# A change to a kernel

A Trainium2 kernel in raw Bass. Each change is traced through the code before it is run; then its result is given, and at the end why.

## The inputs

From the reference program:

~~~python
kernel_name = 'mk_conv_preact_d2_conv_nchw128_r2_985831'
~~~

The reference program's inputs, by name, type and shape:

~~~text
x: float32 [16, 64, 64, 64]
L0_conv_w_in: float32 [128, 64]
L0_conv_b_in: float32 [128]
L0_conv_kg_w1: float32 [128, 128]
L0_conv_kg_b1: float32 [128]
L0_conv_kg_w2: float32 [1152, 128]
L0_conv_kg_b2: float32 [1152]
L0_conv_w_out: float32 [64, 128]
L0_conv_b_out: float32 [64]
L1_conv_w_off: float32 [18, 64, 3, 3]
L1_conv_b_off: float32 [18]
L1_conv_w_mask: float32 [9, 64, 3, 3]
L1_conv_b_mask: float32 [9]
L1_conv_w_def: float32 [64, 64, 3, 3]
L1_conv_w_1x1: float32 [64, 91, 1, 1]
L1_conv_b_1x1: float32 [64]
L1_conv_bn_gamma: float32 [64]
L1_conv_bn_beta: float32 [64]
L1_conv_bn_mean: float32 [64]
L1_conv_bn_var: float32 [64]
~~~

## The kernel

This version passes the check below. Parts that the changes do not touch are left out, as marked.

~~~python
from contextlib import ExitStack
import concourse.bass as bass
from concourse import mybir
F32 = mybir.dt.float32
I32 = mybir.dt.int32
ALU = mybir.AluOpType
ACT = mybir.ActivationFunctionType
B, C, H, W = 16, 64, 64, 64
HID = 2 * C
PIX = H * W
KK = 9
CH = 512
NCH = PIX // CH
# ... lines 14 to 17 left out
TR = H + 1
REC = 2 * C
OM = 41
MROW = 32
EPS = 1e-5
PE_TAPS = 6
CONV_STEPS = KK - PE_TAPS
KERNEL_STEPS = 8
CONV_SUMS = KK * NCH // 2
PAIRS = KK // 2
GROUPS = PAIRS + 1
COPIES = GROUPS + 1
PXC = 2 * KK + KK
GRID_X, GRID_Y = OM, OM + 1
CROW = OM + 2
HATS0 = (3, 4, 7)
HATS = (0, 1, 2, 3, 4, 7)
HG = 7
# ... lines 36 to 58 stand in the diff
PLAN_HAT = ((1, "hat_rows"), (1, "hat_up 0"), (3, "hat_up 1"), (4, "hat_post 0"), (5, "hat_out 0"), (5, "hat_up 2"), (6, "hat_post 1"),
            (7, "hat_out 1"), (7, "hat_up 3"), (8, "hat_post 2"), (KK, "hat_post 3"))
PLAN_NEXT_HAT = ((1, "hat_y"), (3, "hat_part"), (4, "hat_x"), (6, "hat_mask"), (8, "hat_weigh"), (KK, "hat_select"))
def has_hat(q):
    return q < B * NCH and q % NCH in (HATS if q >= NCH else HATS0)
def hats_before(q):
    return sum(has_hat(i) for i in range(q))
def taps_before(q):
    return q * KK - hats_before(q)
def groups_of(q):
    return PAIRS if has_hat(q) else GROUPS
def groups_before(q):
    return q * GROUPS - hats_before(q)
def copies_before(q):
    return q * COPIES - 2 * hats_before(q)
# ... lines 74 to 85 stand in the diff
    return isinstance(n, int) and n == 0
def group(b, g, plan, sample, steps):
    done = 0
    for units, step in plan:
# ... lines 90 to 98 stand in the diff
MEAN, VAR, POOL, UNITS, KERN = 400, 401, 402, 403, 404
MATH_STEPS = 17
IDX_STEP = 11
THROTTLE = {0: 1, 2: 2, 4: 3, 6: 4, 7: 5}
REC_SLOT = 16 * NCH // 2
LAST = (TR * PW - PIX) // 2
FIRST_ROWS = 16
FIRST_GROUPS = ((0, 1), (1, 1), (2, 2), (4, 2), (6, 2))
BY_DVE = (1, 3, 4, 5, 6, 7)
FIRST_SUMS = 2 * KK + (NCH - 2) * CONV_STEPS
REC0 = 1 + len(BY_DVE)
ACT_COPIES = tuple(sum(c not in BY_DVE for c in range(n + 1)) for n in range(NCH))
def build(nc, ins, out):
    table = nc.dram_tensor("patch_table", (2 * TR, PW, REC), F32).ap()
    table_rows = table.rearrange("r x d -> (r x) d")
    x = ins["x"].rearrange("b c h w -> b c (h w)")
    y = out.rearrange("b c h w -> b c (h w)")
    with ExitStack() as ctx:
# ... lines 117 to 156 left out
        xb = sb("xb", [128, 2, PIX])
# ... lines 158 to 172 left out
        stat1 = sb("stat1", [128, NCH, 6])
# ... lines 174 to 204 left out
        yo_ps = ps("yo_ps")
# ... lines 206 to 220 left out
        clip, mished = sem("clip"), sem("mished")
        exp_done, ln_done, tanh_done = sem("exp_done"), sem("ln_done"), sem("tanh_done")
        yo_mm, x1_done, st_done = sem("yo_mm"), sem("x1_done"), sem("st_done")
# ... lines 224 to 229 left out
        px_mm, px_done = sem("px_mm"), sem("px_done")
# ... lines 231 to 236 left out
        hat_chosen, hat_lines, hat_mm, hat_scaled = sem("hat_chosen"), sem("hat_lines"), sem("hat_mm"), sem("hat_scaled")
# ... lines 238 to 257 left out
        def span(c):
            return bass.ds(c * CH, CH)
# ... lines 260 to 274 left out
        def inner(buf, lo, hi, r0, c0):
            return buf[lo:hi, bass.ds(r0, ROWS), c0:c0 + W]
        block = ctx.enter_context(nc.Block())
        @block.sync
        def _(sp):
# ... lines 280 to 283 left out
            def load_x(n, h):
                if not is_first(n):
                    sp.wait_ge(x_in[h], n * 16)
                sp.dma_start(xb[C * h:C * h + C, n % 2, :], x[n, :, :] if isinstance(n, int) else x[bass.ds(n, 1), :, :].rearrange("o c p -> (o c) p")).then_inc(x_in[h], 16)
            def store_last(n):
                sp.wait_ge(last_rec, n + 1)
                dst = table_rows[bass.ds((n % 2) * (TR * PW) + PIX, 2 * LAST), :].rearrange("(t p) d -> p t d", p=LAST)
                sp.dma_start(dst, rec_l.rearrange("p (t d) -> p t d", t=2)).then_inc(last_out, 16)
            def store_chunk(n, c):
                sp.wait_ge(rec_done, n * NCH + (c + 2))
                dst = table_rows[bass.ds((n % 2) * (TR * PW) + c * CH, CH), :].rearrange("(p t) d -> p (t d)", t=TILES)
# ... lines 295 to 302 left out
            def load_hat_image(n):
# ... lines 304 to 308 left out
                for r in range(2 * HI):
                    i, upper = r // 2, r % 2
                    t = HT if r < 2 * HI - 1 else 1
                    row = n % 2 * TR + HG * r
                    src = table[row:row + 2 * t - 1:2, 1:1 + W, :].rearrange("t x d -> x t d")
                    sp.dma_start(hat_image[C * upper:C * upper + C, n % 2, i, 0:t, :], src).then_inc(hat_in, 16)
            def store_out(b, g):
                sp.wait_ge(oc_done, b * NCH + g + 2)
                dst = y[b, :, span(g)] if isinstance(b, int) else y[bass.ds(b, 1), :, span(g)].rearrange("o c p -> (o c) p")
                sp.dma_start(dst, oc[:, :]).then_inc(oc_out, 16)
            sp.dma_start(xb[C:, 0, 0:PIX // 2], x[0, :, 0:PIX // 2]).then_inc(x_first, 16)
            sp.dma_start(xb[C:, 0, PIX // 2:], x[0, :, PIX // 2:]).then_inc(x_in[1], 16)
# ... lines 321 to 372 left out
        def _(pool):
# ... lines 374 to 378 left out
            def image(b):
# ... lines 380 to 382 left out
                for two in range(0, NCH // 2):
                    for i in range(2):
                        q = b * NCH + two * 2 + i
                        pool.wait_ge(ixu_done, q + 1)
                        for k in range(KK - 1 if has_hat(q) else KK):
                            if k in THROTTLE and q > 0:
                                pool.wait_ge(tap_mm, GROUPS + groups_before(q - 1) + min(THROTTLE[k], groups_of(q - 1)))
                            for t in range(TILES):
                                pool.indirect_dma_start(gat[:, k, t * 2 * REC:(t + 1) * 2 * REC], None, table_rows,
                                                        bass.IndirectOffsetOnAxis(ixu[:, i, k, t:t + 1], 0)).then_inc(gathered[k], 16)
# ... lines 393 to 395 left out
        def _(pe):
# ... lines 397 to 401 left out
            def warm_up(columns, times):
                for _ in range(times):
                    pe.matmul(z_ps[:, 0:columns], xb[C:, 0, 0:128], xb[C:, 0, 0:columns], start=True, stop=True)
            def x_mean(n):
                pe.wait_ge(kernel_dve, n * KERNEL_STEPS + 1)
                if n > 1:
                    pe.wait_ge(rec_done, n * NCH + 1)
                pe.matmul(steps_ps(n)[:, MEAN:MEAN + 1], pair2[C:, :], aggr0[C:, 0:1], start=True, stop=True).then_inc(kernel_pe, 1)
            def x_var(n):
                pe.wait_ge(kernel_dve, n * KERNEL_STEPS + 4)
                pe.matmul(steps_ps(n)[:, VAR:VAR + 1], pair2[C:, :], sq0[C:, :], start=True, stop=True).then_inc(kernel_pe, 1)
            def x_norm(n):
                pe.wait_ge(kernel_dve, n * KERNEL_STEPS + 6)
                pe.matmul(steps_ps(n)[:, POOL:POOL + 1], w_in[C:, :], dev0[C:, :], start=True, stop=True).then_inc(kernel_pe, 1)
            def hidden_units(n):
                pe.wait_ge(kernel_act, n * 3 + 2)
                pe.matmul(steps_ps(n)[:, UNITS:UNITS + 1], kg_w1[:, :], pooled[:, :], start=True, stop=True).then_inc(kernel_pe, 1)
            def kernels(n):
                pe.wait_ge(kernel_act, n * 3 + 3)
                for k in range(KK):
                    m = pe.matmul(steps_ps(n)[:, KERN + k:KERN + k + 1], kg_w2[:, k, :], hcx[:, :], start=True, stop=True)
                m.then_inc(kernel_pe, 1)
            def banks_free(n):
                pe.wait_ge(x1_done, n * NCH + 1)
                pe.wait_ge(rec_done, n * NCH + 1)
                pe.wait_ge(px_done, n * NCH + 1)
            def hidden(n, s):
                if s == 0 and n == 1:
                    pe.wait_ge(set_dve, 1)
                elif s == 0 and n > 1:
# ... lines 432 to 439 left out
            def taps(s, j):
                if s == 1 and j == 0:
                    pe.wait_ge(xh_done, NCH + 2)
                if s == 3:
                    pe.wait_ge(mished, j + 1)
# ... lines 445 to 448 left out
            def project(n, s, buf=0):
                for j in range(2):
                    q = n * NCH + s * 2 + j
                    pe.wait_ge(mished, q + 1)
                    if n == 0 and s > 0:
                        pe.wait_ge(x1_done, s * 2 + 1)
                    pe.matmul(project_ps(n, j)[:, :], w_out[:, :], mish[buf][:, j, :], start=True, stop=True).then_inc(yo_mm, 1)
            def group_mean(n):
                pe.wait_ge(gn_dve, n * GN_STEPS + 1)
                pe.matmul(stat_ps(n)[:, 0:1], pair2[:, :], aggr1[:, 0:1], start=True, stop=True).then_inc(gn_pe, 1)
            def group_var(n):
                pe.wait_ge(gn_dve, n * GN_STEPS + 4)
                pe.matmul(stat_ps(n)[:, 1:2], pair2[:, :], sq1[:, :], start=True, stop=True).then_inc(gn_pe, 1)
            def last_row(n):
                pe.wait_ge(np_done, n * 2 + 2)
                for t in range(2):
                    m = pe.transpose(row_ps(n)[0:LAST, (t + 1) * REC:(t + 2) * REC], np_runs[:, PIX + t * LAST:PIX + (t + 1) * LAST], ident[:, :])
                m.then_inc(last_mm, 1)
            def to_table(n, c):
                q = n * NCH + c
                if c == 0:
                    pe.wait_ge(last_rec, n + 1)
                pe.wait_ge(rec_done, q + 1)
                for t in range(TILES):
                    m = pe.transpose(tr_ps[:, t * 128:(t + 1) * 128], np_runs[:, c * CH + t:(c + 1) * CH:TILES], ident[:, :])
                m.then_inc(tr_mm, 1)
            def first_table(c):
# ... lines 476 to 481 left out
                elif c - 2 in BY_DVE:
# ... lines 483 to 489 left out
            def first_offsets(c):
                pe.wait_ge(om_act, c + 2)
                offsets(0, c, 1)
# ... lines 493 to 498 left out
                    for j in range(2):
                        m = pe.matmul(om_ps[C * j:C * j + OM, :], w_om[:, i, :], inner(np1, 0, 128, (s * 2 + j) * ROWS + 2 * (i // 3), i % 3),
                                      start=(i == 0), stop=(i == 5))
                m.then_inc(om_mm, 2)
            def offsets(n, c, j, lo=0, hi=6):
                for i in range(lo, hi):
                    m = pe.matmul((om_ps, yo_ps)[j][0:OM, :], w_om[:, i, :], inner(np1, 0, 128, c * ROWS + 2 * (i // 3), i % 3),
                                  start=(i == 0), stop=(i == 5))
                if hi == 6:
                    m.then_inc(om_mm, 1)
            def pixels_of(n, tile, t, last):
                rows = slice(side(n), side(n) + OM)
                m = pe.matmul(pixel_ps(n)[:, t * PXC:(t + 1) * PXC], cat[rows, tile * 128:(tile + 1) * 128], to_px[rows, :], start=True, stop=True)
                if last:
                    m.then_inc(px_mm, last_tiles[t])
            ups, after_px = [0], []
# ... lines 515 to 520 stand in the diff
                    after_px.append(n * NCH + s * 2 + 3)
                for t in range(2 * TILES):
                    pixels_of(n, s * 2 * TILES + t, t, t == 2 * TILES - 1)
            def first_pixels(n, c):
                if c == 0:
                    pe.wait_ge(last_rec, n + 1)
                pe.wait_ge(om_done, n * NCH + c + 1)
                pe.wait_ge(px_done, n * NCH + c + 1)
                for t in range(TILES):
                    pixels_of(n, c * TILES + t, t, t == TILES - 1)
            def transposes(q, p):
                pe.wait_ge(summed, KK + taps_before(q) + min(2 * p + 2, KK))
                pe.wait_ge(tap_done, copies_before(q) + p + 2)
                for t in range(TILES if p < PAIRS else TILES // 2):
                    m = pe.transpose(tap_ps[0][:, t * 128:(t + 1) * 128], pairs[:, p, t, :] if p < PAIRS else single[:, t, :], ident[:, :])
                m.then_inc(tap_mm, 1)
# ... lines 537 to 540 left out
            def product(q, p):
                pe.wait_ge(tap_done, copies_before(q) + p + 3)
                if p == 0:
                    rows = slice(side(q // NCH), side(q // NCH) + OM)
                    to_z(w_cat[rows, :], cat[rows, span(q % NCH)], start=True)
# ... lines 546 to 568 left out
            def hat_y(q):
                h = hats_before(q)
                rows = slice(side(q // NCH), side(q // NCH) + CROW)
                if h == 0:
                    pe.wait_ge(hat_consts, ALL_HAT)
                else:
                    pe.wait_ge(hat_chosen, HI * h)
                pe.wait_ge(px_done, (q // NCH + 1) * NCH + 1)
                pe.matmul(hat_rows_ps[:, :], hat_sel[rows, 0, :], cat[rows, span(q % NCH)], start=True, stop=True).then_inc(hat_spread, 1)
            def hat_x(q):
                h = hats_before(q)
                rows = slice(side(q // NCH), side(q // NCH) + CROW)
                pe.wait_ge(hat_parted, h + 1)
                pe.matmul(hat_rows_ps[:, :], hat_sel[rows, 1, :], cat[rows, span(q % NCH)], start=True, stop=True).then_inc(hat_spread, 1)
            def hat_mask(q):
                h = hats_before(q)
                rows = slice(side(q // NCH), side(q // NCH) + CROW)
                pe.wait_ge(hat_act, 4 * h + 3)
                pe.matmul(hat_rows_ps[:, :], hat_sel[rows, 2, :], cat[rows, span(q % NCH)], start=True, stop=True).then_inc(hat_spread, 1)
            def hat_up(q, t):
# ... lines 589 to 597 left out
                if t % 2 == 0:
                    if after_px:
                        pe.wait_ge(px_done, after_px.pop())
# ... lines 601 to 610 left out
            x_mean(0)
            warm_up(128, 1)
            x_var(0)
            warm_up(128, 1)
            hidden(0, 0)
            x_norm(0)
            hidden(0, 1)
            hidden_units(0)
            kernels(0)
# ... lines 620 to 623 left out
            for s in range(1, NCH // 2):
                for j in range(2):
                    taps(s, j)
                if s > 1:
                    project(0, s - 2, s % 2)
            project(0, 2, 0)
            x_mean(1)
# ... lines 631 to 634 left out
            project(0, NCH // 2 - 1, 1)
            x_var(1)
            x_norm(1)
            group_mean(0)
            group_var(0)
            hidden_units(1)
            first_table(0)
            first_table(1)
            offsets(0, 0, 0, 0, 3)
            first_table(2)
            first_table(3)
            offsets(0, 0, 0, 3, 6)
            first_table(4)
            first_table(5)
            last_row(0)
            first_table(6)
            first_table(7)
            first_pixels(0, 0)
            kernels(1)
            pe.wait_ge(rec_done, ACT_COPIES[NCH - 1] + REC0)
            pe.wait_ge(rec_dve, len(BY_DVE))
            for s in range(NCH // 2):
                hidden(1, s)
# ... lines 658 to 682 stand in the diff
                image(b, True, True)
            image(B - 2, True, False)
            image(B - 1, False, False)
        @block.scalar
        def _(act):
            act.sem_inc(xh_done, 2)
            act.sem_inc(px_done, 1)
            act.sem_inc(tap_done, 2)
            act.sem_inc(zs_done, 1)
            act.sem_inc(rec_done, REC0)
            act.sem_inc(om_act, 2)
            act.wait_ge(weights_in, ALL_WEIGHTS)
            act.wait_ge(consts_set, 3)
            act.activation(bn_tmp[:, :], bn_var, ACT.Sqrt, bias=eps_c[:, :]).then_inc(set_act, 1)
            def x_var(n):
                act.wait_ge(kernel_pe, n * 5 + 2)
                act.activation(std0[:, :], steps_ps(n)[:, VAR:VAR + 1], ACT.Sqrt, bias=eps_c[:, :]).then_inc(kernel_act, 1)
            def x_norm(n):
                act.wait_ge(kernel_pe, n * 5 + 3)
                act.activation(pooled[:, :], steps_ps(n)[:, POOL:POOL + 1], ACT.Identity, bias=b_in).then_inc(kernel_act, 1)
            def hidden_units(n):
                act.wait_ge(kernel_pe, n * 5 + 4)
                act.activation(hcx[:, :], steps_ps(n)[:, UNITS:UNITS + 1], ACT.Relu, bias=kg_b1).then_inc(kernel_act, 1)
            def hidden(n, s):
# ... lines 707 to 711 left out
                if n > 1:
                    if s == 0:
                        act.wait_ge(kernel_dve, n * KERNEL_STEPS + 7)
                    for j in range(2):
                        act.wait_ge(xh_mm, n * NCH + s * 2 + (j + 1))
                        act.activation(n0[C:, j, :], xb[C:, n % 2, span(s * 2 + j)], ACT.Identity, bias=mr0[C:, 2:3],
# ... lines 718 to 722 left out
            def exp(n, s, buf=0):
# ... lines 724 to 737 left out
            def ln(n, s, buf=0):
# ... lines 739 to 746 left out
            def tanh(n, s, buf=0):
# ... lines 748 to 755 left out
            def group_var(n):
                act.wait_ge(gn_pe, n * 2 + 2)
                act.activation(std1[:, :], stat_ps(n)[:, 1:2], ACT.Sqrt, bias=eps_c[:, :]).then_inc(gn_act, 1)
            def normalise(n):
                act.wait_ge(gn_dve, n * GN_STEPS + 6)
                for r0, r1, done in ((0, FIRST_ROWS, np_first), (FIRST_ROWS, H, np_done)) if n == 0 else ((0, H, np_done),):
                    act.activation(np1[C:, r0:r1, 1:1 + W], xb[C:, n % 2, r0 * W:r1 * W].rearrange("p (r w) -> p r w", w=W),
                                   ACT.Identity, bias=nmean1[C:, :], scale=rinv1[C:, :]).then_inc(done, 1)
                if n > 0:
                    act.activation(np1[0:C, 1:1 + H, 1:1 + W], xb[0:C, n % 2, :].rearrange("p (r w) -> p r w", w=W),
                                   ACT.Identity, bias=nmean1[0:C, :], scale=rinv1[0:C, :]).then_inc(np_done, 1)
            def last_row(n):
                act.wait_ge(last_mm, n + 1)
                act.wait_ge(last_out, n * 16 + 16)
                act.wait_ge(rec_out[1], n * (NCH // 2) * 16 + 16)
                act.activation(rec_l.rearrange("p (t c h) -> p t h c", t=2, h=2),
                               row_ps(n)[0:LAST, REC:3 * REC].rearrange("p (t h c) -> p t h c", t=2, h=2), ACT.Copy).then_inc(last_rec, 1)
            def to_table(n, c):
                act.wait_ge(tr_mm, n * NCH + (c + 3))
                if c == 0:
                    act.wait_ge(last_out, n * 16 + 32)
                else:
                    act.wait_ge(rec_out[(c - 1) % 2], (n * (NCH // 2) + (c - 1) // 2) * 16 + 32)
                act.activation(rec[:, :, :].rearrange("p t (c h) -> p t h c", h=2),
                               tr_ps[:, :].rearrange("p (t h c) -> p t h c", t=TILES, h=2), ACT.Copy).then_inc(rec_done, 1)
# ... lines 781 to 784 left out
            def offsets_two(n, s):
                for j in range(2):
                    offsets(n, s * 2 + j, j)
            def offsets(n, c, j):
# ... lines 789 to 792 left out
                offs = cat[side(n):side(n) + MROW, span(c)]
                mask = cat[side(n) + MROW:side(n) + OM, span(c)]
# ... lines 795 to 798 left out
            def to_pixels(n, s):
                q0 = n * NCH + s * 2
                act.wait_ge(px_mm, q0 + 4)
                act.activation(px[:, bass.ds(s * (2 * TILES), 2 * TILES), :],
                               pixel_ps(n)[:, 0:2 * TILES * PXC].rearrange("p (t o) -> p t o", o=PXC), ACT.Copy).then_inc(px_done, 2)
            def first_pixels(n, c):
                q = n * NCH + c
                act.wait_ge(px_mm, q + 3)
                act.activation(px[:, c * TILES:(c + 1) * TILES, :], xh_ps[:, 0:TILES * PXC].rearrange("p (t o) -> p t o", o=PXC), ACT.Copy).then_inc(px_done, 1)
            def indices(q):
                act.activation(ixu[:, bass.ds(q % 2, 1), :, :].rearrange("p o k t -> p (o k t)"),
                               idx[:, bass.ds(q % NCH, 1), :, :].rearrange("p o k t -> p (o k t)"), ACT.Copy).then_inc(ixu_done, 1)
# ... lines 811 to 813 left out
            def next_indices(n):
                act.wait_ge(math, n * 2 * MATH_STEPS + IDX_STEP)
                indices(n * NCH)
            def sample(b, g, lo=0, hi=KK, within=True):
                q = b * NCH + g
                if within and lo == 0 and q > 0:
                    for i, (g0, _) in enumerate(FIRST_GROUPS):
# ... lines 821 to 842 left out
            def hat_rows(q):
# ... lines 844 to 852 left out
            def hat_y(q):
                h = hats_before(q)
                if h == 0:
                    act.wait_ge(hat_consts, ALL_HAT)
                act.wait_ge(hat_spread, 3 * h + 1)
                act.activation(hat_g[:, :], hat_rows_ps[:, :], ACT.Identity, bias=hat_c[:, HI + HT:HI + HT + 1], scale=1.0 / HG).then_inc(hat_act, 1)
                act.wait_ge(hat_act, 4 * h + 1)
                act.activation(hat_g[:, :], hat_g[:, :], ACT.Identity, bias=hat_c[:, HI + HT + 1:HI + HT + 2]).then_inc(hat_act, 1)
            def hat_x(q):
                h = hats_before(q)
                act.wait_ge(hat_spread, 3 * h + 2)
                act.activation(hat_h[:, :], hat_rows_ps[:, :], ACT.Abs, bias=hat_c[:, HI + HT + 2:HI + HT + 3]).then_inc(hat_act, 1)
                act.wait_ge(hat_act, 4 * h + 3)
                act.activation(hat_h[:, :], hat_h[:, :], ACT.Relu, bias=one_c[:, :], scale=-1.0).then_inc(hat_act, 1)
            def sample_end(b, g, lo, hi):
                sample(b, g, lo, hi, False)
            x_var(0)
            act.wait_ge(cleared, 2)
            hidden(0, 0)
            x_norm(0)
            hidden(0, 1)
            hidden_units(0)
            for s in range(2, NCH // 2):
                hidden(0, s)
            for s in range(NCH // 2):
                exp(0, s, s % 2)
                ln(0, s, s % 2)
                tanh(0, s, s % 2)
            x_var(1)
            x_norm(1)
            group_var(0)
            hidden_units(1)
            normalise(0)
            first_table(0)
            act.activation(tanh_c[:, :], half_c[:, :], ACT.Tanh)
            act.wait_ge(set_dve, 2)
            first_table(2)
            offsets(0, 0, 0)
            last_row(0)
            first_pixels(0, 0)
            first_index(0)
            for s in range(NCH // 2):
                hidden(1, s)
            offsets(0, 1, 1)
# ... lines 897 to 918 stand in the diff
                image(b, True, True)
            image(B - 2, True, False)
            image(B - 1, False, False)
        @block.vector
        def _(dve):
            dve.sem_inc(x1_done, 1)
            dve.sem_inc(oc_done, 1)
            dve.sem_inc(conv, 1)
            dve.sem_inc(n0_done, 1)
            dve.sem_inc(summed, KK)
            dve.memset(eps_c[:, :], EPS).then_inc(consts_set, 1)
            dve.memset(half_c[:, :], 0.5).then_inc(consts_set, 1)
            dve.memset(one_c[:, :], 1.0).then_inc(consts_set, 1)
            def hidden(n, s):
                for j in range(2):
                    q = n * NCH + s * 2 + j
                    dve.wait_ge(xh_mm, q + 1)
                    dve.tensor_scalar(n0[C:, j, :], xb[C:, n % 2, span(s * 2 + j)], mr0[C:, 0:1], mr0[C:, 1:2],
                                      ALU.subtract, ALU.mult).then_inc(n0_done, 1)
            def x_stats(n, s):
                if n == 0 and s == 0:
                    dve.wait_ge(x_first, 16)
                elif s == (2 if n == 0 else 0):
                    dve.wait_ge(x_in[1], n * 16 + 16)
                for j in range(2):
                    dve.bn_stats(stat0[C:, bass.ds(s * 2 + j, 1), :].rearrange("p o s -> p (o s)"), xb[C:, n % 2, span(s * 2 + j)]).then_inc(x_stat_done, 1)
            def x_mean(n):
                dve.wait_ge(x_stat_done, n * NCH + NCH)
                dve.bn_aggr(aggr0[C:, :], stat0[C:, :, :].rearrange("p c s -> p (c s)")).then_inc(kernel_dve, 1)
            def x_var(n):
                done = n * KERNEL_STEPS
                dve.wait_ge(kernel_pe, n * 5 + 1)
                dve.tensor_copy(mr0[C:, 0:1], steps_ps(n)[C:, MEAN:MEAN + 1]).then_inc(kernel_dve, 1)
                dve.tensor_tensor(dev0[C:, :], aggr0[C:, 0:1], steps_ps(n)[C:, MEAN:MEAN + 1], ALU.subtract).then_inc(kernel_dve, 1)
                dve.wait_ge(kernel_dve, done + 3)
                dve.scalar_tensor_tensor(sq0[C:, :], dev0[C:, :], dev0[C:, :], aggr0[C:, 1:2], ALU.mult, ALU.add).then_inc(kernel_dve, 1)
            def x_norm(n):
                done = n * KERNEL_STEPS
                dve.wait_ge(kernel_act, n * 3 + 1)
                dve.reciprocal(mr0[C:, 1:2], std0[C:, :]).then_inc(kernel_dve, 1)
                dve.wait_ge(kernel_dve, done + 5)
                dve.tensor_tensor(dev0[C:, :], dev0[C:, :], mr0[C:, 1:2], ALU.mult).then_inc(kernel_dve, 1)
                dve.scalar_tensor_tensor(mr0[C:, 2:3], mr0[C:, 0:1], -1.0, mr0[C:, 1:2], ALU.mult, ALU.mult).then_inc(kernel_dve, 1)
            def kernels(n):
                done = n * KERNEL_STEPS
                dve.wait_ge(kernel_pe, n * 5 + 5)
                dve.tensor_tensor(kb[:, :], steps_ps(n)[:, KERN:KERN + KK], kg_b2[:, :], ALU.add).then_inc(kernel_dve, 1)
                dve.wait_ge(kernel_dve, done + 8)
                if n == 0:
                    for k in range(PE_TAPS):
                        dve.tensor_scalar(diag[:, k, :], ident[:, :], kb[:, k:k + 1], None, ALU.mult).then_inc(diag_done, 1)
# ... lines 970 to 976 left out
                        if k == 0:
                            if j == 0:
                                dve.wait_ge(xh_done, 5)
                            dve.tensor_scalar(acc, src, kb[:, k:k + 1], None, ALU.mult).then_inc(conv, 1)
                            continue
                        if k == first:
                            dve.wait_ge(taps_mm, s * 2 + (j - 1))
                        else:
                            dve.wait_ge(conv, done + 2 * (k - first) + j)
                        dve.scalar_tensor_tensor(acc, src, kb[:, k:k + 1], acc, ALU.mult, ALU.add).then_inc(conv, 1)
                for j in range(2):
                    if s > 1:
                        dve.wait_ge(yo_mm, s * 2 + (j - 1))
                    dve.wait_ge(conv, done + 2 * (KK - first) + j)
                    dve.tensor_scalar(mish[buf][:, j, :], conv_ps[s][j][:, :], 20.0, None, ALU.min).then_inc(clip, 1)
            def convolve(n, s, row):
# ... lines 993 to 999 stand in the diff
                    src = xh[:, s * 2 * ROWS + k // 3:(s + 1) * 2 * ROWS + k // 3, k % 3:k % 3 + W]
                    if k == 0:
                        dve.tensor_scalar(acc, src, kb[:, k:k + 1], None, ALU.mult).then_inc(conv_sum, 1)
                    else:
                        dve.wait_ge(conv_sum, done + k)
                        dve.scalar_tensor_tensor(acc, src, kb[:, k:k + 1], acc, ALU.mult, ALU.add).then_inc(conv_sum, 1)
            def project(n, s, buf=0):
                if n > 0:
                    u = uc[:, :, :].rearrange("p j c -> p (j c)")
                    dve.wait_ge(tanh_done, n * NCH + s * 2 + 2)
                    dve.tensor_tensor(u, u, conv2_ps[:, :], ALU.mult).then_inc(mished, 2)
                    return
                for j in range(2):
                    dve.wait_ge(tanh_done, s * 2 + (j + 1))
                    dve.tensor_tensor(mish[buf][:, j, :], mish[buf][:, j, :], conv_ps[s][j][:, :], ALU.mult).then_inc(mished, 1)
            def residual(n, s):
                if s == 0:
                    dve.wait_ge(x_in[0], n * 16 + 16)
                for j in range(2):
                    q = n * NCH + s * 2 + j
# ... lines 1020 to 1027 stand in the diff
            def group_var(n):
                dve.wait_ge(gn_pe, n * 2 + 1)
                dve.tensor_copy(gmean1[:, :], stat_ps(n)[:, 0:1]).then_inc(gn_dve, 1)
                dve.tensor_tensor(dev1[:, :], aggr1[:, 0:1], stat_ps(n)[:, 0:1], ALU.subtract).then_inc(gn_dve, 1)
                dve.wait_ge(gn_dve, n * GN_STEPS + 3)
                dve.scalar_tensor_tensor(sq1[:, :], dev1[:, :], dev1[:, :], aggr1[:, 1:2], ALU.mult, ALU.add).then_inc(gn_dve, 1)
            def normalise(n):
                dve.wait_ge(gn_act, n + 1)
                dve.reciprocal(rinv1[:, :], std1[:, :]).then_inc(gn_dve, 1)
                dve.wait_ge(gn_dve, n * GN_STEPS + 5)
                dve.scalar_tensor_tensor(nmean1[:, :], gmean1[:, :], -1.0, rinv1[:, :], ALU.mult, ALU.mult).then_inc(gn_dve, 1)
                dve.tensor_copy(rstd1, rinv1[:, :]).then_inc(gn_dve, 1)
                if n > 0:
                    return
                dve.wait_ge(gn_dve, n * GN_STEPS + 7)
                for r0, r1, done in ((0, FIRST_ROWS, np_first), (FIRST_ROWS, H, np_done)):
                    dve.scalar_tensor_tensor(np1[0:C, 1 + r0:1 + r1, 1:1 + W],
                                             xb[0:C, n % 2, r0 * W:r1 * W].rearrange("p (r w) -> p r w", w=W), gmean1[0:C, :],
# ... lines 1046 to 1050 left out
            def points_of(n, part, counter, before, g0, groups):
# ... lines 1052 to 1054 left out
                slots = bass.ds(g0, groups)
                tiles = bass.ds(g0 * TILES, groups * TILES)
                if part == 0:
                    dve.wait_ge(px_done, n * NCH + (g0 + groups + 1))
# ... lines 1059 to 1064 left out
                if part == 1:
# ... lines 1066 to 1071 left out
                    then(11, dve.tensor_scalar(idx[:, slots, :, :].rearrange("p g k t -> p g t k"),
                                               fl[:, tiles, 0:KK].rearrange("p (g t) k -> p g t k", g=groups),
                                               base[:, bass.ds(n, 1)], None, ALU.add))
# ... lines 1075 to 1083 left out
            def points(n, part):
                half = part // 3
                points_of(n, part % 3, math, (n * 2 + half) * MATH_STEPS, half * NCH // 2, NCH // 2)
            def first_points(i):
# ... lines 1088 to 1096 left out
            def sample(b, g, lo=0, hi=KK):
                q = b * NCH + g
                if lo == 0:
                    if g == 0:
                        dve.wait_ge(math, (b + 1) * 2 * MATH_STEPS)
                    dve.tensor_copy(wgt_ps[:, 0:KK * TILES * 4], wgt[:, bass.ds(q % NCH, 1), :, :, :].rearrange("p o k t d -> p (o k t d)")).then_inc(wgt_done, 1)
# ... lines 1103 to 1118 left out
            def hat_part(q):
                dve.wait_ge(hat_act, 4 * hats_before(q) + 2)
                if hats_before(q) > 0:
                    dve.wait_ge(hat_lines, 2 * HT * hats_before(q))
                dve.scalar_tensor_tensor(hat_d[:, :], hat_g[:, :], -float(HG), hat_rows_ps[:, :], ALU.mult, ALU.add).then_inc(hat_parted, 1)
            def hat_weigh(q):
                h = hats_before(q)
                dve.wait_ge(hat_act, 4 * h + 4)
                dve.wait_ge(hat_spread, 3 * h + 3)
                dve.tensor_tensor(hat_rows_ps[:, :], hat_h[:, :], hat_rows_ps[:, :], ALU.mult).then_inc(hat_weighed, 1)
            def hat_select(q):
                h = hats_before(q)
                dve.wait_ge(hat_weighed, h + 1)
                if h > 0:
                    dve.wait_ge(hat_mm, HT * h)
                for i in range(HI):
                    dve.scalar_tensor_tensor(hat_s[:, i, :], hat_g[:, :], hat_c[:, i:i + 1], hat_rows_ps[:, :], ALU.is_equal, ALU.mult).then_inc(hat_chosen, 1)
# ... lines 1136 to 1140 left out
            def finish(b, g):
                q = b * NCH + g
                dve.wait_ge(zs_done, q + 2)
                dve.wait_ge(oc_out, q * 16 + 16)
                dve.tensor_tensor(oc[:, :], zs[:, :], xb[0:C, b % 2, span(g)], ALU.add).then_inc(oc_done, 1)
            for s in range(NCH // 2):
                x_stats(0, s)
            x_mean(0)
            x_var(0)
            x_norm(0)
            for s in range(NCH // 2):
                hidden(0, s)
            kernels(0)
            for s in range(NCH // 2):
                convolve_first(s, s % 2)
                if s > 0:
                    project(0, s - 1, (s - 1) % 2)
                if s > 1:
                    residual(0, s - 2)
                x_stats(1, s)
            x_mean(1)
            residual(0, NCH // 2 - 2)
            project(0, NCH // 2 - 1, 1)
            step = [0]
            chain = set_chain
            def then(inst):
                step[0] += 1
                inst.then_inc(chain, 1)
                dve.wait_ge(chain, step[0])
# ... lines 1170 to 1180 left out
            then(dve.tensor_tensor(bn_shift[:, :], bn_shift[:, :], beta, ALU.add))
            then(dve.tensor_scalar(half_bom[:, :], vec[0:C + OM, 3:4], 0.5, None, ALU.mult))
            dve.sem_inc(set_dve, 1)
            x_var(1)
            residual(0, NCH // 2 - 1)
            x_norm(1)
            dve.wait_ge(border_out, 32)
            group_mean(0)
            group_var(0)
            normalise(0)
            for c in BY_DVE:
                first_table(c)
            first_points(0)
            kernels(1)
            for s in range(NCH // 2):
                hidden(1, s)
# ... lines 1197 to 1220 stand in the diff
            for b in range(0, B - 2):
                image(b, True, True)
            image(B - 2, True, False)
            image(B - 1, False, False)
def kernel(**inputs):
    import numpy as np
    import concourse.bacc as bacc
    from concourse.bass_utils import run_bass_kernel_spmd
    def get(name):
        return np.asarray(inputs[name])
    arrays = {"x": np.ascontiguousarray(get("x"))}
    p = np.arange(128)
    arrays["ident"] = np.eye(128, dtype=np.float32)
    arrays["pair2"] = ((p[:, None] // 2 == p[None, :] // 2) * np.float32(0.5)).astype(np.float32)
    k = np.arange(KK)
    t = np.arange(NT)
# ... lines 1237 to 1299 left out
~~~

## The check

Each version is built for the chip and then run in the instruction-level simulator with its race detector on. The run must end, and the outputs must be finite and agree with the reference within bounds. A version can fail by a data race, a semaphore race, a deadlock, NaN or inf, wrong values, a read of memory that it has not written, or a refusal by the build. The simulator fills memory that was never written with NaN and refuses most reads of bytes that still belong to an earlier tile.

## Change 1, to the kernel above

~~~diff
--- before.py
+++ after.py
@@ -36,23 +36,26 @@
 HT = 4
 HI = 5
 ROUND = 12582912.0
-PLAN_FIRST = ((2, "convolve 0"), (3, "convolve 1"), (5, "convolve 2"), (6, "exp"), (7, "ln"), (8, "tanh"))
-PLAN_BLOCK0 = ((1, "project"), (3, "residual"), (3, "convolve 0"), (4, "convolve 1"), (5, "convolve 2"), (6, "exp"),
-               (7, "ln"), (8, "tanh"), (8, "finish"))
+PLAN_CONV = (
+    ((1, "convolve 0 0"), (2, "convolve 0 1"), (4, "convolve 0 2"), (5, "exp 0"), (6, "ln 0"), (7, "tanh 0"), (8, "project 0")),
+    ((1, "residual 0"), (2, "convolve 1 0"), (4, "convolve 1 1"), (7, "convolve 1 2"), (8, "exp 1"), (8, "finish")),
+    ((1, "ln 1"), (2, "tanh 1"), (3, "project 1"), (5, "residual 1"), (5, "statistics 0"), (6, "convolve 2 0"), (8, "convolve 2 1"), (8, "finish")),
+    ((1, "convolve 2 2"), (2, "exp 2"), (3, "ln 2"), (4, "tanh 2"), (5, "project 2"), (6, "statistics 1"), (7, "residual 2"), (8, "convolve 3 0"),
+     (8, "finish")),
+    ((1, "convolve 3 1"), (2, "convolve 3 2"), (3, "exp 3"), (4, "ln 3"), (4, "statistics 2"), (5, "tanh 3"), (6, "project 3"), (8, "residual 3"),
+     (8, "statistics 3"), (8, "finish"), (KK, "group_mean")),
+)
 PLAN_START = (
-    ((2, "convolve 0"), (3, "convolve 1"), (3, "first_offsets 2"), (5, "first_offsets 3"), (5, "convolve 2"), (6, "first_pixels 1"), (6, "exp"),
-     (6, "first_offsets 4"), (7, "ln"), (7, "first_points 2"), (8, "tanh"), (8, "first_offsets 5"), (KK, "first_pixels 2")),
-    ((1, "project"), (3, "residual"), (3, "convolve 0"), (3, "first_offsets 6"), (4, "convolve 1"), (4, "first_offsets 7"), (5, "first_pixels 3"),
-     (5, "convolve 2"), (6, "exp"), (6, "first_points 3"), (7, "ln"), (8, "tanh"), (8, "finish")),
-    ((1, "project"), (3, "residual"), (3, "convolve 0"), (4, "convolve 1"), (5, "convolve 2"), (6, "exp"), (6, "first_points 4"),
-     (7, "ln"), (8, "tanh"), (8, "finish")),
+    ((3, "first_offsets 2"), (5, "first_offsets 3"), (6, "first_pixels 1"), (6, "first_offsets 4"), (7, "first_points 2"), (8, "first_offsets 5"),
+     (KK, "first_pixels 2")),
+    ((3, "first_offsets 6"), (4, "first_offsets 7"), (5, "first_pixels 3"), (6, "first_points 3")),
+    ((6, "first_points 4"),),
 )
-PLAN_NORM = ((1, "project"), (3, "residual"), (4, "group_mean"), (5, "group_var"), (6, "normalise"), (8, "finish"))
 PLAN_PREPARE = (
-    ((1, "last_row"), (1, "offsets 0"), (2, "to_table 0"), (2, "x_stats 0"), (3, "to_table 1"), (4, "offsets 1"), (4, "to_pixels 0"),
-     (5, "to_table 2"), (5, "x_stats 1"), (6, "to_table 3"), (7, "to_pixels 1"), (8, "to_table 4"), (8, "finish")),
-    ((1, "offsets 2"), (2, "to_table 5"), (2, "points 0"), (3, "offsets 3"), (3, "to_pixels 2"), (4, "points 1"), (4, "to_table 6"),
-     (5, "x_stats 2"), (5, "to_table 7"), (6, "points 2"), (6, "to_pixels 3"), (7, "x_stats 3"), (8, "finish")),
+    ((1, "group_var"), (2, "normalise"), (2, "x_stats 0"), (4, "last_row"), (4, "offsets 0"), (5, "to_table 0"), (5, "x_stats 1"), (6, "to_table 1"),
+     (7, "offsets 1"), (7, "to_table 2"), (8, "to_pixels 0"), (8, "finish"), (KK, "to_table 3")),
+    ((1, "to_table 4"), (1, "offsets 2"), (2, "to_pixels 1"), (3, "to_table 5"), (3, "points 0"), (4, "offsets 3"), (4, "to_table 6"), (5, "points 1"),
+     (5, "to_pixels 2"), (5, "to_table 7"), (5, "x_stats 2"), (6, "points 2"), (7, "to_pixels 3"), (7, "x_stats 3"), (8, "finish")),
     ((1, "x_mean"), (1, "points 3"), (2, "x_var"), (2, "points 4"), (2, "next_indices"), (3, "x_norm"), (3, "points 5"),
      (4, "hidden_units"), (5, "kernel_taps"), (6, "kernels"), (6, "hidden 0"), (7, "hidden 1"), (8, "hidden 2"), (8, "finish"), (KK, "hidden 3")),
 )
@@ -74,12 +77,9 @@
 def by_unit(*plans):
     return tuple(sorted((step for plan in plans for step in plan), key=lambda step: step[0]))
 def plan_of(b, g):
-    if g == 0:
-        plan = PLAN_START[0] if b == 0 else PLAN_FIRST
-    elif g < 4:
-        plan = PLAN_START[g] if b == 0 and g < 3 else PLAN_BLOCK0
-    else:
-        plan = PLAN_NORM if g == 4 else PLAN_PREPARE[g - 5]
+    plan = PLAN_CONV[g] if g < 5 else PLAN_PREPARE[g - 5]
+    if b == 0 and g < len(PLAN_START):
+        plan = by_unit(plan, PLAN_START[g])
     q = b * NCH + g
     return by_unit(plan, PLAN_HAT if has_hat(q) else (), PLAN_NEXT_HAT if has_hat(q + 1) else ())
 def is_first(n):
@@ -90,9 +90,9 @@
         if units > done:
             sample(b, g, done, units)
             done = units
-        name, _, number = step.partition(" ")
+        name, *numbers = step.split()
         if name in steps:
-            steps[name](b, g, int(number or 0))
+            steps[name](b, g, *(int(i) for i in numbers))
     if done < KK:
         sample(b, g, done, KK)
 GN_STEPS = 7
@@ -515,6 +515,7 @@
             last_tiles = {TILES - 1: 1, 2 * TILES - 1: 2}
             def to_pixels(n, s):
                 pe.wait_ge(om_done, n * NCH + s * 2 + 2)
+                pe.wait_ge(px_done, n * NCH + s * 2 + 1)
                 if n > 0 and ups[0]:
                     pe.wait_ge(hat_scaled, ups[0])
                 if n > 0:
@@ -658,25 +659,25 @@
             offsets(0, 1, 1)
             first_pixels(0, 1)
             def image(b, more, further):
-                steps = {"project": lambda b, g, i: project(b + 1, g - 1),
-                         "group_mean": lambda b, g, i: group_mean(b + 1), "group_var": lambda b, g, i: group_var(b + 1),
-                         "last_row": lambda b, g, i: last_row(b + 1), "to_table": lambda b, g, i: to_table(b + 1, i),
+                steps = {"project": lambda b, g, i: project(b + 1, i),
+                         "group_mean": lambda b, g: group_mean(b + 1), "group_var": lambda b, g: group_var(b + 1),
+                         "last_row": lambda b, g: last_row(b + 1), "to_table": lambda b, g, i: to_table(b + 1, i),
                          "offsets": lambda b, g, i: offsets_two(b + 1, i), "to_pixels": lambda b, g, i: to_pixels(b + 1, i)} if more else {}
                 if b == 0:
                     steps["first_offsets"] = lambda b, g, i: first_offsets(i)
                     steps["first_pixels"] = lambda b, g, i: to_pixels(0, i)
-                steps["hat_y"] = lambda b, g, i: hat_y(b * NCH + g + 1)
-                steps["hat_x"] = lambda b, g, i: hat_x(b * NCH + g + 1)
-                steps["hat_mask"] = lambda b, g, i: hat_mask(b * NCH + g + 1)
+                steps["hat_y"] = lambda b, g: hat_y(b * NCH + g + 1)
+                steps["hat_x"] = lambda b, g: hat_x(b * NCH + g + 1)
+                steps["hat_mask"] = lambda b, g: hat_mask(b * NCH + g + 1)
                 steps["hat_up"] = lambda b, g, i: hat_up(b * NCH + g, i)
                 steps["hat_out"] = lambda b, g, i: hat_out(b * NCH + g, i)
                 if further:
                     steps["hidden"] = lambda b, g, i: hidden(b + 2, i)
-                    steps["x_mean"] = lambda b, g, i: x_mean(b + 2)
-                    steps["x_var"] = lambda b, g, i: x_var(b + 2)
-                    steps["x_norm"] = lambda b, g, i: x_norm(b + 2)
-                    steps["hidden_units"] = lambda b, g, i: hidden_units(b + 2)
-                    steps["kernel_taps"] = lambda b, g, i: kernels(b + 2)
+                    steps["x_mean"] = lambda b, g: x_mean(b + 2)
+                    steps["x_var"] = lambda b, g: x_var(b + 2)
+                    steps["x_norm"] = lambda b, g: x_norm(b + 2)
+                    steps["hidden_units"] = lambda b, g: hidden_units(b + 2)
+                    steps["kernel_taps"] = lambda b, g: kernels(b + 2)
                 for g in range(0, NCH):
                     group(b, g, plan_of(b, g), sample, steps)
             for b in range(0, B - 2):
@@ -897,22 +898,22 @@
             first_pixels(0, 1)
             first_index(1)
             def image(b, more, further):
-                steps = {"exp": lambda b, g, i: exp(b + 1, g), "ln": lambda b, g, i: ln(b + 1, g), "tanh": lambda b, g, i: tanh(b + 1, g),
-                         "group_var": lambda b, g, i: group_var(b + 1), "normalise": lambda b, g, i: normalise(b + 1),
-                         "last_row": lambda b, g, i: last_row(b + 1), "to_table": lambda b, g, i: to_table(b + 1, i),
-                         "next_indices": lambda b, g, i: next_indices(b + 1),
+                steps = {"exp": lambda b, g, i: exp(b + 1, i), "ln": lambda b, g, i: ln(b + 1, i), "tanh": lambda b, g, i: tanh(b + 1, i),
+                         "group_var": lambda b, g: group_var(b + 1), "normalise": lambda b, g: normalise(b + 1),
+                         "last_row": lambda b, g: last_row(b + 1), "to_table": lambda b, g, i: to_table(b + 1, i),
+                         "next_indices": lambda b, g: next_indices(b + 1),
                          "offsets": lambda b, g, i: offsets_two(b + 1, i), "to_pixels": lambda b, g, i: to_pixels(b + 1, i)} if more else {}
                 if b == 0:
                     steps["first_offsets"] = lambda b, g, i: offsets(0, i, i % 2)
                     steps["first_pixels"] = lambda b, g, i: to_pixels(0, i)
-                steps["hat_rows"] = lambda b, g, i: hat_rows(b * NCH + g)
-                steps["hat_y"] = lambda b, g, i: hat_y(b * NCH + g + 1)
-                steps["hat_x"] = lambda b, g, i: hat_x(b * NCH + g + 1)
+                steps["hat_rows"] = lambda b, g: hat_rows(b * NCH + g)
+                steps["hat_y"] = lambda b, g: hat_y(b * NCH + g + 1)
+                steps["hat_x"] = lambda b, g: hat_x(b * NCH + g + 1)
                 if further:
                     steps["hidden"] = lambda b, g, i: hidden(b + 2, i)
-                    steps["x_var"] = lambda b, g, i: x_var(b + 2)
-                    steps["x_norm"] = lambda b, g, i: x_norm(b + 2)
-                    steps["hidden_units"] = lambda b, g, i: hidden_units(b + 2)
+                    steps["x_var"] = lambda b, g: x_var(b + 2)
+                    steps["x_norm"] = lambda b, g: x_norm(b + 2)
+                    steps["hidden_units"] = lambda b, g: hidden_units(b + 2)
                 for g in range(0, NCH):
                     group(b, g, plan_of(b, g), sample_end if g == NCH - 1 else sample, steps)
             for b in range(0, B - 2):
@@ -993,7 +994,7 @@
                 if s == 0 and row == 0:
                     dve.wait_ge(xh_done, n * NCH + (NCH + 2))
                 if s > 0 and row == 0:
-                    dve.wait_ge(mished, n * NCH + s * 2)
+                    dve.wait_ge(x1_done, n * NCH + s * 2 + 1)
                 done = (n - 1) * CONV_SUMS + s * KK
                 acc = conv2_ps[:, :].rearrange("p (r w) -> p r w", r=2 * ROWS)
                 for k in range(3 * row, 3 * row + 3):
@@ -1020,8 +1021,13 @@
                     own = xb[:, n % 2, span(s * 2 + j)]
                     dve.wait_ge(yo_mm, q + 3)
                     dve.scalar_tensor_tensor(own, project_ps(n, j)[:, :], b_out, own, ALU.add, ALU.add).then_inc(x1_done, 1)
+                if n == 0:
+                    statistics(0, s)
+            def statistics(n, s):
+                for j in range(2):
+                    q = n * NCH + s * 2 + j
                     dve.wait_ge(x1_done, q + 2)
-                    dve.bn_stats(stat1[:, bass.ds(s * 2 + j, 1), :].rearrange("p o s -> p (o s)"), own).then_inc(st_done, 1)
+                    dve.bn_stats(stat1[:, bass.ds(s * 2 + j, 1), :].rearrange("p o s -> p (o s)"), xb[:, n % 2, span(s * 2 + j)]).then_inc(st_done, 1)
             def group_mean(n):
                 dve.wait_ge(st_done, n * NCH + NCH)
                 dve.bn_aggr(aggr1[:, :], stat1[:, :, :].rearrange("p c s -> p (c s)")).then_inc(gn_dve, 1)
@@ -1197,24 +1203,24 @@
             first_points(1)
             dve.sem_inc(math, 2 * MATH_STEPS)
             def image(b, more, further):
-                steps = {"convolve": lambda b, g, i: convolve(b + 1, g, i),
-                         "project": lambda b, g, i: project(b + 1, g - 1),
-                         "residual": lambda b, g, i: residual(b + 1, g - 1), "group_mean": lambda b, g, i: group_mean(b + 1),
-                         "group_var": lambda b, g, i: group_var(b + 1), "normalise": lambda b, g, i: normalise(b + 1),
+                steps = {"convolve": lambda b, g, i, row: convolve(b + 1, i, row),
+                         "project": lambda b, g, i: project(b + 1, i),
+                         "residual": lambda b, g, i: residual(b + 1, i), "statistics": lambda b, g, i: statistics(b + 1, i), "group_mean": lambda b, g: group_mean(b + 1),
+                         "group_var": lambda b, g: group_var(b + 1), "normalise": lambda b, g: normalise(b + 1),
                          "points": lambda b, g, i: points(b + 1, i)} if more else {}
                 if further:
                     steps["x_stats"] = lambda b, g, i: x_stats(b + 2, i)
-                    steps["x_mean"] = lambda b, g, i: x_mean(b + 2)
-                    steps["x_var"] = lambda b, g, i: x_var(b + 2)
-                    steps["x_norm"] = lambda b, g, i: x_norm(b + 2)
-                    steps["kernels"] = lambda b, g, i: kernels(b + 2)
+                    steps["x_mean"] = lambda b, g: x_mean(b + 2)
+                    steps["x_var"] = lambda b, g: x_var(b + 2)
+                    steps["x_norm"] = lambda b, g: x_norm(b + 2)
+                    steps["kernels"] = lambda b, g: kernels(b + 2)
                 if b == 0:
                     steps["first_points"] = lambda b, g, i: first_points(i)
-                steps["hat_part"] = lambda b, g, i: hat_part(b * NCH + g + 1)
-                steps["hat_weigh"] = lambda b, g, i: hat_weigh(b * NCH + g + 1)
-                steps["hat_select"] = lambda b, g, i: hat_select(b * NCH + g + 1)
+                steps["hat_part"] = lambda b, g: hat_part(b * NCH + g + 1)
+                steps["hat_weigh"] = lambda b, g: hat_weigh(b * NCH + g + 1)
+                steps["hat_select"] = lambda b, g: hat_select(b * NCH + g + 1)
                 steps["hat_post"] = lambda b, g, i: hat_post(b * NCH + g, i)
-                steps["finish"] = lambda b, g, i: finish(b, g - 1)
+                steps["finish"] = lambda b, g: finish(b, g - 1)
                 for g in range(0, NCH):
                     group(b, g, plan_of(b, g), sample, steps)
                 finish(b, NCH - 1)
~~~

### Trace

1. The hunks in order.
   - Plan tables: PLAN_CONV spreads the blocks of image b+1 over groups 0 to 4. PLAN_START keeps only image 0's extra steps. group_var and normalise move later, into group 5, and last_row, to_table 0 to 5 and to_pixels move later within groups 5 and 6.
   - `plan_of`: merges by `by_unit`.
   - `group`: `step.split()`, several numbers or none.
   - PE `to_pixels`: new `pe.wait_ge(px_done, n * NCH + s * 2 + 1)`.
   - PE, ACT and DVE lambdas: arity, and an explicit block index.
   - `convolve`: row 0 waits on `x1_done` instead of `mished`.
   - `residual`: the `bn_stats` part moves to `statistics`, reading xb, writing stat1, counting st_done.

2. Do names and arity match? "convolve 0 0" gives two numbers, and DVE's lambda takes `b, g, i, row`. "project 0" and "exp 0" give one, for `i`. "group_mean", "finish", "hat_y" and "next_indices" give none, and each lambda is `b, g`. "hat_up 0", "hat_post 0" and "first_points 2" carry one, and theirs keep `i`. ACT "hat_rows" has none and its lambda has none. No mismatch.

3. Is every step still there once? Convolve s rows 0, 1, 2 appear for s=0 (group 0), s=1 (group 1), s=2 (group 2 rows 0, 1, group 3 row 2), s=3 (group 3 row 0, group 4 rows 1, 2). exp, ln, tanh, project, residual and statistics each appear for 0 to 3. "finish" is in groups 1 to 7, and `finish(b, NCH - 1)` follows. to_table 0 to 7, offsets 0 to 3, to_pixels 0 to 3, x_stats 0 to 3 and points 0 to 5 are complete and ascending.

4. conv2_ps and uc have one copy. Can block s overwrite block s-1? DVE order: project 0 at group 0 unit 8, residual 0 at group 1 unit 1, convolve 1 0 at unit 2. Then project 1 at group 2 unit 3, residual 1 at 5, convolve 2 0 at 6. Then project 2 at group 3 unit 5, residual 2 at 7, convolve 3 0 at 8. The wait is `x1_done >= n*NCH + s*2 + 1`. x1_done starts at 1, so for n=1, s=1 it is 11: 1 + 8 + the two of residual(1, 0). Residual waits `yo_mm`, PE's project waits `mished`, so the old wait is implied, and PE's read of mish too. exp s comes after the sums of convolve s, so overwriting uc inherits that order. The same chain holds if project's output lies in the banks of conv2_ps.

5. conv_sum: `done = (n - 1) * CONV_SUMS + s * KK`. For n=1, s=2, row 1: done 18, k=3 waits 21, exactly the sums issued. Row 2 falls in group 3 unit 1, still before block 3. For n=14, s=3: 13*36+27=495, k=8 waits 503, filled by this block's first eight sums. The count closes.

6. Cross-engine cycles in the block chain? Block 0: convolve 0 2 at 4, exp 5, ln 6, tanh 7, project 8 on DVE then PE, residual next group. Block 1: convolve 1 2 at unit 7, exp 8, then ln 1, tanh 2, project 3, residual 5. Block 2: convolve 1, exp 2, ln 3, tanh 4, project 5, residual 7. Block 3: convolve 2, exp 3, ln 4, tanh 5, project 6, residual 8. Every consumer stands at a unit no earlier than its producer. Within unit 8 of group 0, DVE's project needs only tanh at 7, and PE waits for DVE, not the reverse.

7. statistics: block 0 at group 2 unit 5, block 1 at group 3 unit 6, block 2 at group 4 unit 4, block 3 at group 4 unit 8 after residual 3. Each waits `x1_done >= q + 2`; for n=1, s=3, j=1: q=15, 17 = 1+16, reached. `group_mean` at KK waits st_done n*8+8. For n == 0 `residual` calls `statistics(0, s)`, so image 0 is served.

8. Image 0 extras in group 0: PE has project 0 at 8 before first_offsets 5, which writes yo_ps by `offsets(0, c, 1)`, while residual 0 reads project_ps(1, j) only in group 1. Could that be yo_ps? The definition of project_ps is left out. The old plan had project at 1, residual at 3 and first_offsets 6 at 3, and PE's first_offsets waits only om_act, which no DVE residual raises. A shared bank would already have been unordered there, and that version passed, so project_ps(1, ·) is apart from yo_ps.

9. The new px_done wait. px_done starts at 1, each to_pixels adds 2, image 0's two first_pixels add 1 each. to_pixels(0, 1) waits 3 = 1+1+1, to_pixels(0, 3) waits 7, to_pixels(1, 0) waits 9 = 1+8, to_pixels(1, 3) waits 15. All are raised by earlier ACT steps at no later unit. No hang, and the wait protects the pixel bank.

10. Tail of the norm. DVE group_mean at group 4 KK, PE's at the same unit, group_var at group 5 unit 1 on all three, normalise at 2, last_row at 4, to_table 0 at 5. PE last_row waits np_done n*2+2, then ACT. stat_ps's bank is not printed. Sharing it with hat_up's output would meet hat_post 3 at KK, but old group_mean at 4 likewise met hat_up 1's pending output of unit 3. Hats run in groups 0 to 4 and 7 and the next-hat steps in 7, 0 to 3 and 6, so hat_rows_ps is idle in group 5 and through the end of group 4.

11. points 0 at group 6 unit 3 waits px_done n*8+5, from to_pixels 0 (group 5 unit 8) and 1 (group 6 unit 2). points 3 at group 7 unit 1 waits n*8+9, to_pixels 3 being at group 6 unit 7. Hat_up in group 7 pops waits on those same counts. hat_y for the next image at group 7 waits all of image b+1's pixels, ready. The wgt slots of points 5 were copied to wgt_ps one by one, at the starts of groups 4 to 7.

12. SP order for store_chunk, store_last and store_out is left out and unchanged. finish(b, 4) at group 5 unit 8 needs the store of chunk b,3, whose finish stands at group 4 unit 8. to_table 3 and 4 now follow it. An SP order that puts store_out(b, 3) after table chunk 3 would hang, and no printed line shows that.

13. Weighed: counts, arity and the order on every engine close. The riskiest new access is convolve's row 0 overwriting conv2_ps, closed by `dve.wait_ge(x1_done, n * NCH + s * 2 + 1)`. What remains is aliasing and SP order not printed. The forecast is a pass.

Verdict before the run: it passes the check (chance of passing: 80 in 100).

### Result

The version passed the check. It also gave the right result on a Trainium2 chip.

## Why change 1 passed

A near version failed with a data race:

~~~text
PsumBankConflict: PSUM bank conflict (core 0): PE WRITE(yo_ps) and the earlier Activation READ(yo_ps) both use PSUM bank 4, partitions 0-31, and nothing orders them: the earlier instruction is Activation instruction #219 and engine PE is only synchronized with Activation instructions through #218.
Prior Instruction I-27543 : ACT Activation out=[dt.float32@px_set+432:[[864, 128], [1, 216]]] in=[dt.float32@yo_ps_set:[[512, 128], [1, 216]], 0, 1, 0] func=ActivationFunctionType.Copy  update:S[px_done]+=2
[cut]
~~~

From that version to this one:

~~~diff
--- before.py
+++ after.py
@@ -516,4 +516,5 @@
             def to_pixels(n, s):
                 pe.wait_ge(om_done, n * NCH + s * 2 + 2)
+                pe.wait_ge(px_done, n * NCH + s * 2 + 1)
                 if n > 0 and ups[0]:
                     pe.wait_ge(hat_scaled, ups[0])
~~~

The weakest place is the pixel bank `yo_ps` in image n's offsets phase. The message names an Activation Copy of 216 columns into `px_set+432`; 432 = 16 tiles × 27, so it is `to_pixels` with s = 2. The PE writer is cut. It is likely PE `to_pixels(n, 3)`.

In the old plan `to_pixels 2` came before `to_table 6` on ACT. PE's `to_table 7` waits `rec_done` at q + 1, which needs table copy 6, so PE also knew that the earlier pixel copy had finished. The new plan has `(4, "to_table 6")`, then `(5, "to_pixels 2"), (5, "to_table 7")`, then `(7, "to_pixels 3")`. Copy 6 now precedes the pixel copy, and that implied order is lost.

The added `pe.wait_ge(px_done, n * NCH + s * 2 + 1)` restores it: for n = 1, s = 3 it waits 15 = 1 + 8 + 6, reached only after copy s = 2. The near version lacks only this line, and its checker found PE synchronised through #218, one short of the reader #219. The Trainium skill's PSUM page states the rule: two engines must be kept apart by bank and quadrant, reads included.

The trace in hindsight. Step 9 reached the deciding line and counted it correctly, but only said that it "protects the pixel bank"; it did not find that moving `to_pixels 2` behind `to_table 6` removed the old order. Step 13 named "convolve's row 0 overwriting conv2_ps" as riskiest; that chain does close, but the near run broke at `yo_ps`. Step 11 is false in "pops waits on those same counts": the two entries popped in group 7 are n*8+9 and n*8+7, while `points` waits n*8+5 and n*8+9. Steps 8, 10 and 12 rested on left-out bank definitions and SP order; the pass settles those doubts for the simulator, and the chip run gave a right result.

To carry over. When a step plan is reordered in a kernel with hand-written semaphores, check for each PSUM bank reused by the next step whether its write was ordered after the previous read only through another step's wait that has now moved.
